# Gated-attention and MoE kernel: first expert weights streamed per token tile through two staging buffers instead of kept resident in SBUF

A Trainium2 kernel in raw Bass, reviewed for correctness before it was run.

## The reference

~~~python
import numpy as np
import jax
import jax.numpy as jnp
def _softmax(x, axis=-1):
    return jax.nn.softmax(x, axis=axis)
def _gelu(x):
    return jax.nn.gelu(x, approximate=True)
def _silu(x):
    return jax.nn.silu(x)
def _sigmoid(x):
    return jax.nn.sigmoid(x)
def _layernorm(x, axis=-1, eps=1e-05):
    m = jnp.mean(x, axis=axis, keepdims=True)
    v = jnp.var(x, axis=axis, keepdims=True)
    return (x - m) / jnp.sqrt(v + eps)
def _scatter_add(tgt, idx, src, axis=0):
    return tgt.at[idx].add(src)
def _segment_sum(src, seg, n):
    return jax.ops.segment_sum(src, seg, n)
kernel_name = 'mk_flamingo_gated_d1_seqx_r4_8d9d30'
def setup_inputs(seed: int=0):
    np.random.seed(seed)
    _w = jnp.asarray
    def _rec_inputs():
        import jax
        import jax.numpy as jnp
        _rk = jax.random.key(seed)
        x = -0.0005207 + 1.001 * jax.random.normal(jax.random.fold_in(_rk, 1), (2, 1024, 256), jnp.float32)
        _lenS = 1024 - jax.random.randint(jax.random.fold_in(_rk, 7), (2,), 0, max(1, 1024 // 4) + 1, jnp.int32)
        _lenS2 = 77 - jax.random.randint(jax.random.fold_in(_rk, 8), (2,), 0, max(1, 77 // 4) + 1, jnp.int32)
        _ctx_1024P = jax.random.normal(jax.random.fold_in(_rk, 12), (2, 16, 256), jnp.float32)
        _ctx_1024c = jax.random.dirichlet(jax.random.fold_in(_rk, 512), 0.3 * jnp.ones((16,), jnp.float32), (2, 77))
        _ctx_1024t = jnp.einsum('bsk,bkd->bsd', _ctx_1024c, _ctx_1024P)
        _ctx_1024t = _ctx_1024t * jax.lax.rsqrt(jnp.mean(jnp.square(_ctx_1024t)) + 1e-12) * 0.953939
        ctx_1024 = 0.00191187 + 0.999416 * (_ctx_1024t + 0.3 * jax.random.normal(jax.random.fold_in(_rk, 612), (2, 77, 256), jnp.float32))
        _validS = jnp.arange(1024)[None, :] < _lenS[:, None]
        _validS2 = jnp.arange(77)[None, :] < _lenS2[:, None]
        _causal = jnp.tril(jnp.ones((1024, 1024), dtype=bool))
        mask_BxS_ff1 = jnp.where(jnp.ones((2, 1024), dtype=bool), 1.0, 0.0).astype(jnp.float32)
        mask_BxS2_ik0 = jnp.where(jnp.broadcast_to(_validS2[:, :], (2, 77)), 0, 1).astype(jnp.int32)
        _g = jax.random.normal(jax.random.fold_in(_rk, 9001), (2, 1), jnp.float32)
        _g = jnp.sign(_g) * jnp.maximum(jnp.abs(_g), 1.0) + (_g == 0) * 1.0
        g_xattn = _g[0]
        g_ffn = _g[1]
        return (x, ctx_1024, mask_BxS_ff1, mask_BxS2_ik0, g_xattn, g_ffn)
    x, ctx_1024, mask_BxS_ff1, mask_BxS2_ik0, g_xattn, g_ffn = _rec_inputs()
    def _L0_xattn_setup():
        import jax, jax.numpy as jnp
        import numpy as np
        B, F, T, D = (8, 64, 32, 256)
        NEG = -1e+30
        key = jax.random.key(seed)
        ks = jax.random.split(key, 10)
        s = 1.0 / np.sqrt(D)
        return {'features': jax.random.normal(ks[0], (B, F, D), jnp.float32), 'masks': jnp.ones((B, F), jnp.float32), 'textual_features': jax.random.normal(ks[1], (B, T, D), jnp.float32), 'q_masks': jax.random.randint(ks[2], (B, T), 0, 2, jnp.int32), 'Ws': jax.random.normal(ks[3], (D, D), jnp.float32) * s, 'W': jax.random.normal(ks[4], (D, D), jnp.float32) * s, 'w': jax.random.normal(ks[5], (D, 1), jnp.float32) * s, 'b': jax.random.normal(ks[6], (1, D), jnp.float32) * s, 'Wcw': jax.random.normal(ks[7], (1, D), jnp.float32) * s, 'bcw': jnp.zeros((1,), jnp.float32), 'Wcb': jax.random.normal(ks[8], (1, D), jnp.float32) * s, 'bcb': jnp.zeros((1,), jnp.float32)}
    _L0_xattn_all = _L0_xattn_setup()
    _L0_xattn_in = {k: v for k, v in _L0_xattn_all.items() if k in ('Ws', 'W', 'w', 'b', 'Wcw', 'bcw', 'Wcb', 'bcb')}
    del _L0_xattn_all
    def _L0_ffn_setup():
        import jax, jax.numpy as jnp
        import numpy as np
        B, S, D, E, K = (4, 512, 256, 8, 2)
        H = 4 * D
        key = jax.random.key(seed)
        k0, k1, k2, k3 = jax.random.split(key, 4)
        x = jax.random.normal(k0, (B, S, D), dtype=jnp.float32)
        router_w = jax.random.normal(k1, (E, D), dtype=jnp.float32) * 0.02
        w1 = jax.random.normal(k2, (E, H, D), dtype=jnp.float32) * 0.02
        w2 = jax.random.normal(k3, (E, D, H), dtype=jnp.float32) * 0.02
        return {'x': x, 'router_w': router_w, 'w1': w1, 'w2': w2}
    _L0_ffn_all = _L0_ffn_setup()
    _L0_ffn_in = {k: v for k, v in _L0_ffn_all.items() if k in ('router_w', 'w1', 'w2')}
    del _L0_ffn_all
    return {'x': x, 'ctx_1024': ctx_1024, 'mask_BxS_ff1': mask_BxS_ff1, 'mask_BxS2_ik0': mask_BxS2_ik0, 'g_xattn': g_xattn, 'g_ffn': g_ffn, 'L0_xattn_Ws': _L0_xattn_in['Ws'], 'L0_xattn_W': _L0_xattn_in['W'], 'L0_xattn_w': _L0_xattn_in['w'], 'L0_xattn_b': _L0_xattn_in['b'], 'L0_xattn_Wcw': _L0_xattn_in['Wcw'], 'L0_xattn_bcw': _L0_xattn_in['bcw'], 'L0_xattn_Wcb': _L0_xattn_in['Wcb'], 'L0_xattn_bcb': _L0_xattn_in['bcb'], 'L0_ffn_router_w': _L0_ffn_in['router_w'], 'L0_ffn_w1': _L0_ffn_in['w1'], 'L0_ffn_w2': _L0_ffn_in['w2']}
def reference(x, ctx_1024, mask_BxS_ff1, mask_BxS2_ik0, g_xattn, g_ffn, L0_xattn_Ws, L0_xattn_W, L0_xattn_w, L0_xattn_b, L0_xattn_Wcw, L0_xattn_bcw, L0_xattn_Wcb, L0_xattn_bcb, L0_ffn_router_w, L0_ffn_w1, L0_ffn_w2):
    import jax
    import jax.numpy as jnp
    def _L0_xattn_ref(features, masks, textual_features, q_masks, Ws, W, w, b, Wcw, bcw, Wcb, bcb):
        import jax, jax.numpy as jnp
        import numpy as np
        B, F, T, D = (8, 64, 32, 256)
        NEG = -1e+30
        txt_proj = jnp.einsum('btd,de->bte', textual_features, Ws)
        feat_proj = jnp.einsum('bfd,de->bfe', features, W)
        h = jnp.tanh(txt_proj[:, None, :, :] + feat_proj[:, :, None, :] + b[None, None, :, :][..., 0, :])
        rho = jnp.einsum('bftd,d->bft', h, w[:, 0])
        qm = q_masks.astype(jnp.float32)
        rho = rho + (1.0 - qm)[:, None, :] * NEG
        att = jax.nn.softmax(rho, axis=-1)
        txt_h = jnp.einsum('bft,btd->bfd', att, textual_features)
        w_s = jnp.tanh(jnp.einsum('bfd,od->bfo', txt_h, Wcw) + bcw)
        b_s = jnp.tanh(jnp.einsum('bfd,od->bfo', txt_h, Wcb) + bcb)
        return w_s * features + b_s
    def _L0_ffn_ref(x, router_w, w1, w2):
        import jax, jax.numpy as jnp
        import numpy as np
        B, S, D, E, K = (4, 512, 256, 8, 2)
        H = 4 * D
        b, s, d = x.shape
        e = router_w.shape[0]
        logits = jnp.einsum('bsd,ed->bse', x, router_w)
        probs = jax.nn.softmax(logits, axis=-1)
        topk_vals, topk_idx = jax.lax.top_k(probs, K)
        x_flat = x.reshape(b * s, d)
        vals = topk_vals.reshape(b * s, K)
        idx = topk_idx.reshape(b * s, K)
        out = jnp.zeros_like(x_flat)
        for eid in range(e):
            w = jnp.sum(jnp.where(idx == eid, vals, jnp.zeros((), x.dtype)), axis=-1)
            h = jax.nn.gelu(x_flat @ w1[eid].T, approximate=False)
            y = h @ w2[eid].T
            out = out + w[:, None] * y
        return out.reshape(b, s, d)
    x = x + jnp.tanh(g_xattn[0]) * _L0_xattn_ref(_layernorm(x, axis=-1), mask_BxS_ff1, ctx_1024, mask_BxS2_ik0, L0_xattn_Ws, L0_xattn_W, L0_xattn_w, L0_xattn_b, L0_xattn_Wcw, L0_xattn_bcw, L0_xattn_Wcb, L0_xattn_bcb)
    x = x + jnp.tanh(g_ffn[0]) * _L0_ffn_ref(_layernorm(x, axis=-1), L0_ffn_router_w, L0_ffn_w1, L0_ffn_w2)
    return x
_drawn_inputs = setup_inputs
def setup_inputs(seed=0):
    import zlib
    import numpy as np
    out = dict(_drawn_inputs(seed))
    spreads = {}
    factors = {'L0_xattn_b': 8.0, 'L0_ffn_router_w': 2.678}
    for name, (base, spread) in spreads.items():
        noise = np.random.default_rng([zlib.crc32(name.encode()), seed]).standard_normal(out[name].shape)
        drawn = base * np.exp(spread * noise) if base else spread * noise
        out[name] = jnp.asarray(drawn.astype(out[name].dtype))
    for name, factor in factors.items():
        out[name] = (out[name] * factor).astype(out[name].dtype)
    return out
~~~

## The kernel before

This version passed the check below.

Parts that the change does not touch are left out, as marked.

~~~python
from contextlib import ExitStack
import concourse.bass as bass
from concourse import mybir
ALU = mybir.AluOpType
ACT = mybir.ActivationFunctionType
AX = mybir.AxisListType
F32 = mybir.dt.float32
I32 = mybir.dt.int32
U32 = mybir.dt.uint32
P = 128
B, S, D, T = 2, 1024, 256, 77
E, H = 8, 1024
DC, HC = D // P, H // P
NTOK = B * S
QT = 512
NQ, TPQ = NTOK // QT, QT // P
CG = 4
RS = -(-T // CG)
TP = RS * CG
NBLK = RS * DC
HB = 4
NEG = 1e30
FILL = -3e38
EPS = 1e-5
def full_tiles(n):
    return -(-(2 * n * QT - E * (P - 1)) // P)
MAX_TILES = (2 * NTOK + E * (P - 1)) // P
FQ = 4
FC = 6
TA = 1 + 2 * FQ
TB = TA + FC
TABLE_TILES = (FQ - 1, FQ, FQ, TB - 3 * FQ)
SURE = 0
for _n, _q in zip(TABLE_TILES, (1, 2, 3, 3)):
    SURE = min(SURE + _n, full_tiles(_q))
NT_LAST = MAX_TILES - SURE
TE = TB + NT_LAST
CAP = NTOK + P
NFILL = TE - 1 - 2 * NTOK // P
NROWS = E * CAP + NFILL * P
META = 1 + E
ROW = D + META
S_LINKS = 27
P_LINKS = 1
R_LINKS = 11
def in_register(eng, value):
    return value if isinstance(value, int) else eng.to_reg(value)
class Link:
    def __init__(self, eng, sem, base):
        self.eng, self.sem, self.base, self.n = eng, sem, base, 0
    def __call__(self, ins, first=None):
        self.n += 1
        ins.then_inc(self.sem, 1)
        value = self.base + self.n
        if first:
            value = in_register(self.eng, value)
            self.eng.wait_ge(*first)
        self.eng.wait_ge(self.sem, value)
def flamingo_moe(nc, x, ctxT, mask, columns, scalars, Ws, W, router, w1, w2, out):
    with ExitStack() as ctx:
        def sb(name, shape, dt=F32):
            return ctx.enter_context(nc.sbuf_tensor(name, shape, dt))
        def sem(name):
            return ctx.enter_context(nc.semaphore(name))
        w1_sb = sb("w1_sb", [P, E, DC, H])
        w2_sb = sb("w2_sb", [P, E, HC, D])
        featT = sb("featT", [P, DC, NQ, QT])
        hbuf = sb("hbuf", [P, HB, CG, QT])
        x_res = sb("x_res", [P, TPQ, D])
        x2T = sb("x2T", [P, DC, QT])
        rows = sb("rows", [P, TPQ, ROW])
        W_sb = sb("W_sb", [P, DC, D])
        sc = sb("sc", [P, TPQ, TP])
        tmp = sb("tmp", [P, 2, TPQ, TP])
        rhoT = tmp[:].rearrange("p a t c -> p (a t c)")[:, 0:QT]
        ident = sb("ident", [P, P])
        before = sb("before", [P, P])
        ones = sb("ones", [P, P])
        wpad = sb("wpad", [P, DC, 64])
        txtb = sb("txtb", [P, DC, B, TP])
        cwb = sb("cwb", [P, B, 2, TP])
        mneg = sb("mneg", [P, B, TP])
        cols = sb("cols", [P, 4, DC])
        rT = sb("rT", [P, DC, E])
        gs = sb("gs", [P, 4])
        tg = sb("tg", [P, 2])
        negh = sb("negh", [P, TPQ])
        stats = sb("stats", [P, TPQ, 6])
        mv = sb("mv", [P, NTOK // P, 2])
        var = sb("var", [P, TPQ])
        rstd = sb("rstd", [P, NTOK // P])
        stats2 = sb("stats2", [P, TPQ, 6])
        mv2 = sb("mv2", [P, TPQ, 2])
        var2 = sb("var2", [P, TPQ])
        rstd2 = sb("rstd2", [P, TPQ])
        mx = sb("mx", [P, TPQ])
        den = sb("den", [P, TPQ])
        ws = sb("ws", [P, 2, TPQ])
        wt = sb("wt", [P, 2, TPQ])
        ab = sb("ab", [P, 3, TPQ])
# ... lines 101 to 122 left out
        tabf = sb("tabf", [P, 3, NT_LAST])
        tab_e = sb("tab_e", [P, TE], I32)
        tab_r = sb("tab_r", [P, TE], I32)
        pad_r = sb("pad_r", [P, E], I32)
# ... lines 127 to 140 left out
        scratch = nc.dram_tensor("row_scratch", [NROWS, ROW], F32, kind="Internal").ap()
        def bank(name, n=1):
            return ctx.enter_context(nc.psum_tensor(name, [P, n * 512], F32))
# ... lines 144 to 153 left out
        W_in = sem("W_in")
        w_in = sem("w_in")
        fill_in = sem("fill_in")
        pads_in = sem("pads_in")
# ... lines 158 to 162 left out
        p_link = sem("p_link")
        mv_ok = sem("mv_ok")
        s_link = sem("s_link")
        r_link = sem("r_link")
        var1_ok = sem("var1_ok")
        rstd1_ok = sem("rstd1_ok")
        xn_ok = sem("xn_ok")
        xnT_ps_ok = sem("xnT_ps_ok")
        xnT_sb_ok = sem("xnT_sb_ok")
        feat_ps_ok = sem("feat_ps_ok")
        feat_sb_ok = sem("feat_sb_ok")
        sum_ok = sem("sum_ok")
        h_ok = sem("h_ok")
        h_used = sem("h_used")
        rhoT_ok = sem("rhoT_ok")
        rho_ps_ok = sem("rho_ps_ok")
        shifted_ok = sem("shifted_ok")
        exp_ok = sem("exp_ok")
        ws_ok = sem("ws_ok")
        wt_ok = sem("wt_ok")
        xres_in = sem("xres_in")
        x1_ok = sem("x1_ok")
        x1_out = sem("x1_out")
        rstd2_ok = sem("rstd2_ok")
        x2_ok = sem("x2_ok")
        x2T_ps_ok = sem("x2T_ps_ok")
        x2T_sb_ok = sem("x2T_sb_ok")
        lg_ps_ok = sem("lg_ps_ok")
        pick_ok = sem("pick_ok")
        rexp_ok = sem("rexp_ok")
        count_ps_ok = sem("count_ps_ok")
        rows_ok = sem("rows_ok")
        scattered = sem("scattered")
        table_ok = sem("table_ok")
        xs_in = [sem("xs_in0"), sem("xs_in1")]
        xsT_ps_ok = sem("xsT_ps_ok")
        xsT_ok = sem("xsT_ok")
        h_ps_ok = sem("h_ps_ok")
        hg_ok = sem("hg_ok")
        hT_ps_ok = sem("hT_ps_ok")
        hT_ok = sem("hT_ok")
        meta_ok = sem("meta_ok")
        y_ps_ok = sem("y_ps_ok")
        y_ok = sem("y_ok")
        added = sem("added")
        N_CONST = 4
        POOL_CONSTS = 11
        DVE_CONSTS = 5
        x_rows = x.rearrange("b s d -> (b s) d").rearrange("(t p) d -> p t d", p=P)
        out_rows = out.rearrange("(t p) d -> p t d", p=P)
        PE_P = {13 * k + d: (k + 1, s) for k in range(NQ - 1)
                for d, s in ((1, "turn"), (4, "project0"), (6, "project1"))}
        DVE_P = {13 * k + d: (k + 1, s) for k in range(NQ - 1)
                 for d, s in ((0, "stats"), (3, "norm"), (6, "turned"), (9, "projected0"), (11, "projected1"))}
        PE_S = {0: "turn_scores", 13: "turn_x2", 15: "logits", 18: "count"}
        ACT_S = {6: "exp", 8: "tanh", 19: "exp_router"}
        DVE_S = {5: "mask", 8: "gates", 10: "x1", 12: "stats", 14: "x2", 17: "x2T", 20: "top2",
                 22: "place", 24: "table"}
        def steps(**at):
            table = {k: (m, name) for name, ks in at.items() for m, k in enumerate(ks)}
            assert len(table) == FQ * len(at)
            return table
        PE_F = steps(up0=(4, 11, 19, 29), up1=(5, 12, 20, 30), down0=(7, 14, 22, 32), down1=(8, 15, 23, 33),
                     turn_h=(9, 17, 25, 35))
        PE_X = {6: 0, 13: 1, 27: 2, 31: 3}
        LATE = 2
        ACT_F = steps(gelu0=(6, 13, 21, 31), gelu1=(7, 14, 22, 32))
        DVE_F = steps(x=(10, 17, 30, 35), meta=(9, 16, 27, 36), y=(12, 19, 28, 37), h=(14, 21, 29, 39))
        DIRECT = (range(0, NBLK, 3), range(30), range(27))
        def summed(q, k):
            n = CG if k // DC < RS - 1 else T - CG * (RS - 1)
            return n, n - (1 if n == CG and k in DIRECT[q if isinstance(q, int) else -1] else 0)
        def tile(q, m):
            return FQ * (q - 2) + 1 + m, (1 + m) % 2, FQ // 2 * (q - 2) + (m + 2) // 2
        def tile_at(i):
            return i, i % 2, (i + 1) // 2
        def tile_pair(n, u):
            return TB + 2 * n + u, (TB + u) % 2, n + (TB + u + 1) // 2
        PAIRS = (TE - 1 - TB) // 2
        assert (TE - 1 - TB) % 2 == 0 and FQ % 2 == 0
        block = ctx.enter_context(nc.Block())
        @block.sync
        def _(sp):
            sp.dma_start(xp, x_rows[:, 0:TPQ, :]).then_inc(x_in, 16)
            sp.dma_start(Ws_sb, Ws.rearrange("(c p) e -> p c e", p=P)).then_inc(text_in, 16)
            sp.dma_start(ctx_sb.rearrange("p c (b t) -> p (c b) t", b=B)[:, :, 0:T], ctxT).then_inc(text_in, 16)
            sp.dma_start(cols[:], columns).then_inc(consts_in, 16)
            sp.dma_start(W_sb[:], W.rearrange("(c p) e -> p c e", p=P)).then_inc(W_in, 16)
            sp.dma_start(mask_i[:, :, 0:T], mask.partition_broadcast(P)).then_inc(consts_in, 16)
            sp.dma_start(gs[:], scalars.partition_broadcast(P)).then_inc(consts_in, 16)
            sp.dma_start(rT[:], router).then_inc(consts_in, 16)
            for q in range(1, NQ):
                sp.wait_ge(xn_ok, q)
                sp.dma_start(xp, x_rows[:, TPQ * q:TPQ * (q + 1), :]).then_inc(x_in, 16)
            for e in range(E):
                sp.dma_start(w1_sb[:, e], w1[:, e]).then_inc(w_in, 16)
                sp.dma_start(w2_sb[:, e], w2[:, e]).then_inc(w_in, 16)
            sp.wait_ge(pool_const, POOL_CONSTS)
            for n in range(NFILL):
                r0 = E * CAP + n * P
                sp.dma_start(scratch[r0:r0 + P, :], pad[:]).then_inc(fill_in, 16)
            def res_load(q, first=False):
                if first:
                    sp.wait_ge(setup_ps, 4)
                else:
                    sp.wait_ge(x1_out, 16 * q)
                    sp.wait_ge(x2_ok, q)
                sp.dma_start(x_res[:], x_rows[:, bass.ds(TPQ * q, TPQ), :]).then_inc(xres_in, 16)
            def x1_store(q):
                sp.wait_ge(x1_ok, q + 1)
                sp.dma_start(out_rows[:, bass.ds(TPQ * q, TPQ), :], x_res[:]).then_inc(x1_out, 16)
            def settled(q, tables):
                tables, rows_there, x1_there = (in_register(sp, n) for n in (
                    tables, 16 * 2 * TPQ * (q + 1), 16 * (q + 1)))
                sp.wait_ge(table_ok, tables)
                sp.wait_ge(scattered, rows_there)
                sp.wait_ge(x1_out, x1_there)
            def xs_load(i, par, half):
                if not (isinstance(i, int) and i == 1):
                    sp.wait_ge(meta_ok, i - 1)
                r = sp.value_load(tab_r[0:1, bass.ds(i, 1)], min_val=0, max_val=NROWS - P)
                sp.dma_start(xs[:, par, :], scratch[bass.ds(r, P), :]).then_inc(xs_in[par], 16)
            res_load(0, first=True)
            x1_store(0)
            sp.wait_ge(fill_in, 16 * NFILL)
            settled(0, 1)
            xs_load(*tile_at(1))
            with sp.Fori(2, NQ) as q:
                res_load(q - 1)
                xs_load(*tile(q, 1))
                x1_store(q - 1)
                xs_load(*tile(q, 2))
                settled(q - 1, q)
                xs_load(*tile(q, 3))
                xs_load(*tile(q, 4))
            res_load(NQ - 1)
            xs_load(*tile_at(TA + 1))
            xs_load(*tile_at(TA + 2))
            x1_store(NQ - 1)
            sp.wait_ge(table_ok, NQ)
            for i in range(TA + 3, TB):
                xs_load(*tile_at(i))
            sp.wait_ge(table_ok, NQ + 1)
            for e in range(E):
                r = sp.value_load(pad_r[0:1, e:e + 1], min_val=0, max_val=NROWS - P)
                sp.dma_start(scratch[bass.ds(r, P), :], pad[:]).then_inc(pads_in, 16)
            sp.wait_ge(pads_in, 16 * E)
            settled(NQ - 1, NQ + 1)
            xs_load(*tile_at(TB))
            xs_load(*tile_at(TB + 1))
            with sp.Fori(0, PAIRS - 1) as n:
                xs_load(*tile_pair(n + 1, 0))
                xs_load(*tile_pair(n + 1, 1))
            xs_load(*tile_at(TE - 1))
            sp.wait_ge(x1_out, 16 * NQ)
        @block.gpsimd
        def _(pool):
            g = nc.gpsimd
# ... lines 321 to 333 left out
            g.memset(pad[:], 0.0).then_inc(pool_const, 1)
            g.memset(tab_e[:, 0:1], 0).then_inc(pool_const, 1)
            pool.wait_ge(pool_const, 9)
            g.iota(pad[:, D:D + 1].bitcast(I32), pattern=[[0, 1]], base=NTOK,
# ... lines 338 to 346 left out
            def scatter(q):
                count = in_register(pool, q + 1)
                pool.wait_ge(pool_const, POOL_CONSTS)
                pool.wait_ge(rows_ok, count)
                for t in range(TPQ):
                    for k in range(2):
                        g.indirect_dma_start(
                            out=scratch, out_offset=bass.IndirectOffsetOnAxis(ap=slot[:, k, t:t + 1], axis=0),
                            in_=rows[:, t, :], in_offset=None).then_inc(scattered, 16)
            def add(i, par, half):
                y_count, add_count = in_register(pool, i + 2), in_register(pool, 16 * (i + 1))
                pool.wait_ge(pool_const, POOL_CONSTS)
                pool.wait_ge(y_ok, y_count)
                pool.wait_ge(added, add_count)
                g.indirect_dma_start(
                    out=out, out_offset=bass.IndirectOffsetOnAxis(ap=meta[:, par, 0:1].bitcast(I32), axis=0),
                    in_=y_sb[:], in_offset=None, compute_op=ALU.add).then_inc(added, 16)
            root(0)
            scatter(0)
            with pool.Fori(2, NQ) as q:
                add(*tile(q, -1))
                root(q - 1)
                add(*tile(q, 0))
                scatter(q - 1)
                add(*tile(q, 1))
                add(*tile(q, 2))
            for i in range(TA, TB):
                add(*tile_at(i - 1))
# ... lines 375 to 385 left out
        def _(act):
# ... lines 387 to 389 left out
            def tanh_block(q, k, bb):
# ... lines 391 to 395 left out
                for j in range(m, n):
                    ins = s.activation(hbuf[:, k % HB, j, :], featT[:, c, bass.ds(q, 1), :].rearrange("p o t -> p (o t)"),
                                       ACT.Tanh, bias=txtb[:, c, bb, CG * r + j:CG * r + j + 1])
                ins.then_inc(h_ok, 1)
# ... lines 400 to 413 left out
            def quarter(q, bb, settling, tiles):
                for k in range(NBLK):
                    tanh_block(q, k, bb)
                    if settling and k in ACT_S:
                        settle(ACT_S[k], q - 1)
                    if tiles and k in ACT_F:
                        m, step = ACT_F[k]
                        gelu(tile(q, m)[0], int(step[-1]))
            quarter(0, 0, False, False)
            quarter(1, 0, True, False)
# ... lines 424 to 441 left out
        def _(pe):
            t = nc.tensor
            pe.wait_ge(text_in, 16 * 2)
            pe.wait_ge(dve_const, 2)
            for e in range(DC):
                for c in range(DC):
# ... lines 448 to 450 left out
            def gate_projections():
                pe.wait_ge(dve_const, DVE_CONSTS)
                for k in range(2):
                    for c in range(DC):
# ... lines 455 to 457 left out
            def prepare(step, q):
                if step == "turn":
                    pe.wait_ge(xn_ok, q + 1)
                    for c in range(DC):
                        if q:
                            pe.wait_ge(feat_sb_ok, DC * (q - 1) + c + 1)
                        for n in range(TPQ):
                            ins = t.transpose(misc[c][:, n * P:(n + 1) * P], xn[:, n, c * P:(c + 1) * P], ident[:])
                        ins.then_inc(xnT_ps_ok, 1)
                else:
                    if q == 0:
                        pe.wait_ge(W_in, 16)
                    e = int(step[-1])
                    pe.wait_ge(xnT_sb_ok, DC * (q + 1))
                    for c in range(DC):
                        ins = t.matmul(misc[e][:], W_sb[:, c, e * P:(e + 1) * P], xnT[:, c, :],
                                       start=(c == 0), stop=(c == DC - 1))
                    ins.then_inc(feat_ps_ok, 1)
            def rho_block(q, k):
                r, c = k // DC, k % DC
                pe.wait_ge(h_ok, NBLK * q + k + 1)
                n = CG if r < RS - 1 else T - CG * (RS - 1)
                for j in range(n):
                    last = r == RS - 1 or (r == RS - 2 and j >= T - CG * (RS - 1))
                    ins = t.matmul(rho[32 * j:32 * j + 32, :], wpad[:, c, 31 - r:63 - r], hbuf[:, k % HB, j, :],
                                   start=(k == 0), stop=(last and c == DC - 1), skip_group_check=True)
                ins.then_inc(h_used, 1)
            def settle(step, q):
                if step == "turn_scores":
                    pe.wait_ge(rhoT_ok, q + 1)
                    for n in range(TPQ):
                        ins = t.transpose(misc[0][:, n * P:(n + 1) * P], rhoT[:, n * P:(n + 1) * P], ident[:])
                    ins.then_inc(rho_ps_ok, 1)
                elif step == "turn_x2":
                    pe.wait_ge(x2_ok, q + 1)
                    for c in range(DC):
                        for n in range(TPQ):
                            ins = t.transpose(misc[c][:, n * P:(n + 1) * P], rows[:, n, c * P:(c + 1) * P], ident[:])
                        ins.then_inc(x2T_ps_ok, 1)
                elif step == "logits":
                    pe.wait_ge(x2T_sb_ok, DC * (q + 1))
                    for n in range(TPQ):
                        for c in range(DC):
                            ins = t.matmul(misc[0][:, n * E:(n + 1) * E], x2T[:, c, n * P:(n + 1) * P],
                                           rT[:, c, :], start=(c == 0), stop=(c == DC - 1))
                    ins.then_inc(lg_ps_ok, 1)
                elif step == "count":
                    pe.wait_ge(pick_ok, q + 1)
                    m = pick[:, 2].rearrange("p t e -> p (t e)")
                    t.matmul(misc[1][:, 0:TPQ * E], before[:], m, start=True, stop=True)
                    t.matmul(misc[1][:, TPQ * E:2 * TPQ * E], ones[:], m, start=True,
                             stop=True).then_inc(count_ps_ok, 1)
            def turn_x(i, par, half, late=False):
                pe.wait_ge(xs_in[par], 16 * half)
                if late:
                    pe.wait_ge(hT_ok, 2 * i)
                elif not (isinstance(i, int) and i == 1):
                    pe.wait_ge(hT_ok, 2 * (i - 1))
                for c in range(DC):
                    ins = t.transpose(xsT_ps[:, c * P:(c + 1) * P], xs[:, par, c * P:(c + 1) * P], ident[:])
                ins.then_inc(xsT_ps_ok, 1)
            def up(i, c2, e):
                pe.wait_ge(xsT_ok, i)
                for c in range(DC):
                    ins = t.matmul(h_ps[:, 512 * c2:512 * (c2 + 1)], xsT[:, c, :],
                                   w1_sb[:, bass.ds(e, 1), c, 512 * c2:512 * (c2 + 1)],
                                   start=(c == 0), stop=(c == DC - 1))
                ins.then_inc(h_ps_ok, 1)
            def down(i, half, e):
                if half == 0:
                    pe.wait_ge(hT_ok, 2 * (i + 1))
                    pe.wait_ge(y_ok, i + 1)
                for c in range(HC // 2 * half, HC // 2 * (half + 1)):
                    ins = t.matmul(y_ps, hgT[:, c, :], w2_sb[:, bass.ds(e, 1), c, :],
                                   start=(c == 0), stop=(c == HC - 1))
                if half == 1:
                    ins.then_inc(y_ps_ok, 1)
            def turn_h(i, x_before=True):
                if x_before:
                    pe.wait_ge(xsT_ok, i + 1)
                for c2 in range(2):
                    pe.wait_ge(hg_ok, 2 * (i - 1) + c2 + 1)
                    for c in range(HC // 2 * c2, HC // 2 * (c2 + 1)):
                        ins = t.transpose(hT_ps[:, c * P:(c + 1) * P], hg[:, c * P:(c + 1) * P], ident[:])
                    ins.then_inc(hT_ps_ok, 1)
            def expert(i):
                return pe.value_load(tab_e[0:1, bass.ds(i, 1)], min_val=0, max_val=E - 1)
            def quarter(q, preparing, settling, tiles):
                if settling:
                    pe.wait_ge(rhoT_ok, q)
                for k in range(NBLK):
                    rho_block(q, k)
                    if preparing and k in PE_P:
                        prepare(PE_P[k][1], PE_P[k][0])
                    if settling and k in PE_S:
                        settle(PE_S[k], q - 1)
                    if k in PE_X and (tiles or settling and k == max(PE_X)):
                        turn_x(*tile(q, PE_X[k] + 1), late=(PE_X[k] == LATE))
                    if tiles and k in PE_F:
                        m, step = PE_F[k]
                        i = tile(q, m)[0]
                        if step in ("up0", "up1"):
                            up(i, int(step[-1]), expert(i))
                        elif step in ("down0", "down1"):
                            down(i - 1, int(step[-1]), expert(i - 1))
                        else:
                            turn_h(i, x_before=(m != LATE))
            def step(this, following, mid=lambda: None, late=lambda: None):
                i = this[0]
                e = expert(i)
                up(i, 0, e)
                up(i, 1, e)
                mid()
                if following:
                    turn_x(*following)
                e = expert(i - 1)
                down(i - 1, 0, e)
                down(i - 1, 1, e)
                late()
                turn_h(i, bool(following))
            pe.wait_ge(setup_sb, DC)
            prepare("turn", 0)
            prepare("project0", 0)
            prepare("project1", 0)
            gate_projections()
            quarter(0, True, False, False)
            pe.wait_ge(feat_sb_ok, DC * NQ)
            quarter(1, False, True, False)
            pe.wait_ge(w_in, 16 * 2 * E)
            with pe.Fori(2, NQ) as q:
                quarter(q, False, True, True)
            settle("turn_scores", NQ - 1)
            for i in range(TA, TB):
                if i == TA + 2:
                    settle("turn_x2", NQ - 1)
                    step(tile_at(i), tile_at(i + 1), mid=lambda: settle("logits", NQ - 1),
                         late=lambda: settle("count", NQ - 1))
                else:
                    step(tile_at(i), tile_at(i + 1))
            with pe.Fori(0, PAIRS) as n:
                step(tile_pair(n, 0), tile_pair(n, 1))
                step(tile_pair(n, 1), tile_pair(n, 2))
            step(tile_at(TE - 1), None)
            e = expert(TE - 1)
            down(TE - 1, 0, e)
            down(TE - 1, 1, e)
        @block.vector
        def _(dve):
            v = nc.vector
            loaded = (consts_in, 16 * N_CONST)
            v.memset(wpad[:], 0.0).then_inc(dve_const, 1)
            ctx4 = ctx_sb.rearrange("p c (b t) -> p (c b) t", b=B)
            v.memset(ctx4[:, :, T:TP], 0.0).then_inc(dve_const, 1)
            v.memset(mneg[:, :, T:TP], FILL).then_inc(dve_const, 1)
            def constants():
                dve.wait_ge(consts_in, 16 * N_CONST)
                dve.wait_ge(dve_const, 1)
                for c in range(DC):
                    v.tensor_copy(wpad[:, c, 31:32], cols[:, 0, c:c + 1])
                v.tensor_scalar(mneg[:, :, 0:T], mask_i[:, :, 0:T], 1.0, NEG, ALU.subtract,
                                ALU.mult).then_inc(dve_const, 1)
                dve.wait_ge(pool_const, POOL_CONSTS)
                for k in range(2):
                    for c in range(DC):
# ... lines 622 to 637 left out
            def prepare(step, q):
# ... lines 639 to 660 left out
                else:
                    e = int(step[-1])
                    dve.wait_ge(feat_ps_ok, DC * q + e + 1)
                    v.tensor_copy(featT[:, e, q, :], misc[e][:]).then_inc(feat_sb_ok, 1)
            def sum_block(q, k, bb):
                r, c = k // DC, k % DC
                if k >= HB:
                    dve.wait_ge(h_used, NBLK * q + k + 1 - HB)
                elif not (isinstance(q, int) and q == 0):
                    dve.wait_ge(h_used, NBLK * q + k + 1 - HB)
                for j in range(summed(q, k)[1]):
                    ins = v.tensor_scalar(hbuf[:, k % HB, j:j + 1, :], featT[:, c, bass.ds(q, 1), :],
                                          txtb[:, c, bb, CG * r + j:CG * r + j + 1], None, ALU.add)
                ins.then_inc(sum_ok, 1)
            def settle(step, q, bb, link, fresh=False):
# ... lines 676 to 682 left out
                elif step == "mask":
                    dve.wait_ge(rho_ps_ok, q + 1)
                    scores = misc[0][:].rearrange("p (n j r) -> p n r j", n=TPQ, j=CG)[:, :, 0:RS, :]
                    m = wide(mneg[:, bb if isinstance(bb, int) else bass.ds(bb, 1), :].rearrange(
                        "p (r j) -> p r j" if isinstance(bb, int) else "p o (r j) -> p (o r) j", j=CG), TPQ, 1)
                    link(v.tensor_tensor(sc[:].rearrange("p n (r j) -> p n r j", j=CG), scores, m, ALU.add))
                    link(v.tensor_reduce(mx[:], sc[:], AX.X, ALU.max))
                    v.tensor_tensor(sc[:], sc[:], wide(mx[:], TP), ALU.subtract).then_inc(shifted_ok, 1)
                elif step == "gates":
                    dve.wait_ge(exp_ok, q + 1)
                    v.tensor_reduce(den[:], sc[:], AX.X, ALU.add)
                    for k in range(2):
                        cw = cwb[:, bb, k, :] if isinstance(bb, int) else cwb[:, bass.ds(bb, 1), k, :].rearrange(
                            "p o t -> p (o t)")
                        ins = v.tensor_tensor(tmp[:, k], sc[:], wide(cw, TPQ, 1), ALU.mult)
# ... lines 698 to 702 left out
                elif step == "x1":
# ... lines 704 to 706 left out
                    link(v.tensor_scalar(wt[:], wt[:], tg[:, 0:1], None, ALU.mult))
                    link(v.tensor_tensor(ab[:, 0, :], wt[:, 0, :], rstd[:, bass.ds(TPQ * q, TPQ)], ALU.mult))
                    v.tensor_scalar(ab[:, 1, :], ab[:, 0, :], 1.0, None, ALU.add)
                    link(v.tensor_tensor(ab[:, 2, :], ab[:, 0, :], mv[:, bass.ds(TPQ * q, TPQ), 0], ALU.mult))
                    link(v.tensor_tensor(ab[:, 2, :], wt[:, 1, :], ab[:, 2, :], ALU.subtract))
                    for n in range(TPQ):
# ... lines 713 to 723 left out
                elif step == "x2":
                    dve.wait_ge(rstd2_ok, q + 1)
                    if not fresh:
                        dve.wait_ge(scattered, 16 * 2 * TPQ * q)
                    for n in range(TPQ):
# ... lines 729 to 750 left out
                elif step == "place":
# ... lines 752 to 756 left out
                    v.scalar_tensor_tensor(rows[:, :, D + 1:ROW], dl[:], tg[:, 1:2], wide(zs[:], E),
                                           ALU.mult, ALU.mult)
                    v.tensor_copy(rows[:, :, D].bitcast(I32), tokid[:, bass.ds(TPQ * q, TPQ)])
                    dve.wait_ge(count_ps_ok, q + 1)
                    for n in range(TPQ):
# ... lines 762 to 774 left out
            def table(nth, first, n, full=True):
# ... lines 776 to 789 left out
                link(v.tensor_reduce(tabf[:, 0:2, 0:n], ind[:, :, 0:n, :], AX.X, ALU.add))
                v.tensor_scalar(tab_e[:, bass.ds(first, n)], tabf[:, 0, 0:n], float(E - 1), None, ALU.min)
                link(v.scalar_tensor_tensor(tabf[:, 2, 0:n], iotan[:, 0:n], worked[:, 0:1], tabf[:, 1, 0:n],
                                            ALU.add, ALU.subtract))
                link(v.tensor_scalar(tabf[:, 2, 0:n], tabf[:, 2, 0:n], float(P), None, ALU.mult))
                link(v.scalar_tensor_tensor(tab_r[:, bass.ds(first, n)], tabf[:, 0, 0:n], float(CAP), tabf[:, 2, 0:n],
                                            ALU.mult, ALU.add))
                if not full:
                    link(v.tensor_tensor(pad_r[:], region[:], cum[:, 0, :], ALU.add))
                else:
# ... lines 800 to 802 left out
            def turned_x(i):
                dve.wait_ge(xsT_ps_ok, i)
                v.tensor_copy(xsT[:].rearrange("p c k -> p (c k)"), xsT_ps).then_inc(xsT_ok, 1)
            def y_out(i, par):
                dve.wait_ge(y_ps_ok, i + 1)
                dve.wait_ge(added, 16 * (i + 1))
                dve.wait_ge(meta_ok, i + 1)
                e = dve.value_load(tab_e[0:1, bass.ds(i, 1)], min_val=0, max_val=E - 1)
                v.tensor_scalar(y_sb[:], y_ps, meta[:, par, bass.ds(e + 1, 1)], None, ALU.mult).then_inc(y_ok, 1)
            def keep_meta(i, par):
                dve.wait_ge(added, 16 * i)
                v.tensor_copy(meta[:, par, :], xs[:, par, D:ROW]).then_inc(meta_ok, 1)
            def turned_h(i):
                for c2 in range(2):
                    dve.wait_ge(hT_ps_ok, 2 * (i - 1) + c2 + 1)
                    v.tensor_copy(hgT[:].rearrange("p c k -> p (c k)")[:, 512 * c2:512 * (c2 + 1)],
                                  hT_ps[:, 512 * c2:512 * (c2 + 1)]).then_inc(hT_ok, 1)
            EMPTY = 30
            def quarter(q, bb, preparing, settling, tiles):
                dve.wait_ge(feat_sb_ok, DC * NQ if not preparing else 1)
                link = Link(dve, s_link, S_LINKS * (q - 1))
                for k in range(NBLK):
                    if k == 3 and settling:
                        settle("scores_out", q - 1, 0, link)
                    sum_block(q, k, bb)
                    if preparing and k == 0:
                        prepare("projected1", 0)
                        dve.wait_ge(feat_sb_ok, DC)
                    if preparing and k == 4:
                        gate_projections()
                    if preparing and k in DVE_P:
                        prepare(DVE_P[k][1], DVE_P[k][0])
                    if settling and k in DVE_S:
                        fresh = isinstance(q, int) and q == 1
                        if DVE_S[k] != "table":
                            settle(DVE_S[k], q - 1, 0 if fresh else q - 2, link, fresh)
                        else:
                            table(q - 1, 1 + (FQ - 1 if not fresh else 0) + (FQ * (q - 2) if not fresh else 0),
                                  TABLE_TILES[0] if fresh else FQ)
                    if settling and not tiles and k == EMPTY:
                        v.memset(hgT[:, 0:HC // 2, :], 0.0).then_inc(hT_ok, 1)
                        v.memset(hgT[:, HC // 2:, :], 0.0).then_inc(hT_ok, 1)
                        v.memset(y_sb[:], 0.0).then_inc(y_ok, 1)
                    if settling and not tiles and k in DVE_F and DVE_F[k] == (FQ - 1, "x"):
                        turned_x(1)
                    if tiles and k in DVE_F:
                        m, step = DVE_F[k]
                        i, par, _ = tile(q, m)
                        if step == "x":
                            turned_x(i + 1)
                        elif step == "meta":
                            keep_meta(i, par)
                        elif step == "y":
                            y_out(i - 1, 1 - par)
                        else:
                            turned_h(i)
# ... lines 859 to 868 left out
            link = Link(dve, s_link, S_LINKS * (NQ - 1))
            def step(i, par, following=True, before=(), middle=(), behind=()):
                for s in before:
                    settle(s, NQ - 1, 1, link)
                if following:
                    turned_x(i + 1)
                keep_meta(i, par)
                for s in middle:
                    settle(s, NQ - 1, 1, link)
                if isinstance(i, int) and i == TA + 1:
                    table(NQ - 1, 3 * FQ, TABLE_TILES[3])
                turned_h(i)
                y_out(i - 1, 1 - par)
                for s in behind:
                    settle(s, NQ - 1, 1, link)
# ... lines 884 to 894 left out
def kernel(**inputs):
# ... lines 896 to 901 left out
    laid = {
# ... lines 903 to 908 left out
        "router": a["L0_ffn_router_w"].T.reshape(DC, P, E).transpose(1, 0, 2),
        "w1": a["L0_ffn_w1"].transpose(2, 0, 1).reshape(DC, P, E, H).transpose(1, 2, 0, 3),
        "w2": a["L0_ffn_w2"].transpose(2, 0, 1).reshape(HC, P, E, D).transpose(1, 2, 0, 3),
    }
    nc = bacc.Bacc("TRN2", target_bir_lowering=False, num_devices=1, dynamic_dma_scratch_size=8192)
    arrays, args = {}, []
    for name, v in laid.items():
        v = np.ascontiguousarray(v)
        arrays["in_" + name] = v
        args.append(nc.dram_tensor("in_" + name, v.shape, mybir.dt.from_np(v.dtype), kind="ExternalInput").ap())
    out = nc.dram_tensor("out_0", (NTOK + P, D), F32, kind="ExternalOutput").ap()
# ... lines 920 to 923 left out
~~~

## The change

The version before keeps all eight experts' first-layer weights in SBUF, 64 KiB per partition. This version keeps only two staging slots of 8 KiB per partition each, chosen by tile parity. The sync engine reads each tile's expert from `tab_e` and loads that expert's `w1` slice beside the tile's rows, and TensorE takes the slice from the slot instead of indexing by expert. A per-slot semaphore tells TensorE that the weights have landed, and `hT_ok` tells the sync engine that a slot may be overwritten.

~~~diff
--- before.py
+++ after.py
@@ -61,9 +61,9 @@
         def sb(name, shape, dt=F32):
             return ctx.enter_context(nc.sbuf_tensor(name, shape, dt))
         def sem(name):
             return ctx.enter_context(nc.semaphore(name))
-        w1_sb = sb("w1_sb", [P, E, DC, H])
+        w1_st = sb("w1_st", [P, 2, DC, H])
         w2_sb = sb("w2_sb", [P, E, HC, D])
         featT = sb("featT", [P, DC, NQ, QT])
         hbuf = sb("hbuf", [P, HB, CG, QT])
         x_res = sb("x_res", [P, TPQ, D])
@@ -194,8 +194,9 @@
         rows_ok = sem("rows_ok")
         scattered = sem("scattered")
         table_ok = sem("table_ok")
         xs_in = [sem("xs_in0"), sem("xs_in1")]
+        w1_in = [sem("w1_in0"), sem("w1_in1")]
         xsT_ps_ok = sem("xsT_ps_ok")
         xsT_ok = sem("xsT_ok")
         h_ps_ok = sem("h_ps_ok")
         hg_ok = sem("hg_ok")
@@ -254,9 +255,8 @@
             for q in range(1, NQ):
                 sp.wait_ge(xn_ok, q)
                 sp.dma_start(xp, x_rows[:, TPQ * q:TPQ * (q + 1), :]).then_inc(x_in, 16)
             for e in range(E):
-                sp.dma_start(w1_sb[:, e], w1[:, e]).then_inc(w_in, 16)
                 sp.dma_start(w2_sb[:, e], w2[:, e]).then_inc(w_in, 16)
             sp.wait_ge(pool_const, POOL_CONSTS)
             for n in range(NFILL):
                 r0 = E * CAP + n * P
@@ -281,8 +281,12 @@
                 if not (isinstance(i, int) and i == 1):
                     sp.wait_ge(meta_ok, i - 1)
                 r = sp.value_load(tab_r[0:1, bass.ds(i, 1)], min_val=0, max_val=NROWS - P)
                 sp.dma_start(xs[:, par, :], scratch[bass.ds(r, P), :]).then_inc(xs_in[par], 16)
+                e = sp.value_load(tab_e[0:1, bass.ds(i, 1)], min_val=0, max_val=E - 1)
+                if not (isinstance(i, int) and i <= 2):
+                    sp.wait_ge(hT_ok, 2 * (i - 1))
+                sp.dma_start(w1_st[:, par], w1[:, bass.ds(e, 1)].rearrange("p o c m -> p (o c) m")).then_inc(w1_in[par], 16)
             res_load(0, first=True)
             x1_store(0)
             sp.wait_ge(fill_in, 16 * NFILL)
             settled(0, 1)
@@ -515,13 +519,15 @@
                     pe.wait_ge(hT_ok, 2 * (i - 1))
                 for c in range(DC):
                     ins = t.transpose(xsT_ps[:, c * P:(c + 1) * P], xs[:, par, c * P:(c + 1) * P], ident[:])
                 ins.then_inc(xsT_ps_ok, 1)
-            def up(i, c2, e):
-                pe.wait_ge(xsT_ok, i)
+            def up(i, par, count, c2):
+                if c2 == 0:
+                    pe.wait_ge(w1_in[par], 16 * count)
+                    pe.wait_ge(xsT_ok, i)
                 for c in range(DC):
                     ins = t.matmul(h_ps[:, 512 * c2:512 * (c2 + 1)], xsT[:, c, :],
-                                   w1_sb[:, bass.ds(e, 1), c, 512 * c2:512 * (c2 + 1)],
+                                   w1_st[:, par, c, 512 * c2:512 * (c2 + 1)],
                                    start=(c == 0), stop=(c == DC - 1))
                 ins.then_inc(h_ps_ok, 1)
             def down(i, half, e):
                 if half == 0:
@@ -554,20 +560,19 @@
                     if k in PE_X and (tiles or settling and k == max(PE_X)):
                         turn_x(*tile(q, PE_X[k] + 1), late=(PE_X[k] == LATE))
                     if tiles and k in PE_F:
                         m, step = PE_F[k]
-                        i = tile(q, m)[0]
+                        i, par, count = tile(q, m)
                         if step in ("up0", "up1"):
-                            up(i, int(step[-1]), expert(i))
+                            up(i, par, count, int(step[-1]))
                         elif step in ("down0", "down1"):
                             down(i - 1, int(step[-1]), expert(i - 1))
                         else:
                             turn_h(i, x_before=(m != LATE))
             def step(this, following, mid=lambda: None, late=lambda: None):
-                i = this[0]
-                e = expert(i)
-                up(i, 0, e)
-                up(i, 1, e)
+                i, par, count = this
+                up(i, par, count, 0)
+                up(i, par, count, 1)
                 mid()
                 if following:
                     turn_x(*following)
                 e = expert(i - 1)
@@ -582,9 +587,9 @@
             gate_projections()
             quarter(0, True, False, False)
             pe.wait_ge(feat_sb_ok, DC * NQ)
             quarter(1, False, True, False)
-            pe.wait_ge(w_in, 16 * 2 * E)
+            pe.wait_ge(w_in, 16 * E)
             with pe.Fori(2, NQ) as q:
                 quarter(q, False, True, True)
             settle("turn_scores", NQ - 1)
             for i in range(TA, TB):
~~~

## The check

The check is the build for the chip, then a run in the instruction-level simulator with its race detector on. The run must end, and the outputs must be finite and agree with the reference within bounds. The ways it can end:

A. it passes
B. a data race: two accesses to the same memory (SBUF, PSUM or DRAM) that nothing orders, a PSUM bank conflict among them
C. a semaphore race: a wait that different increments can meet, or an increment or clear that is not ordered with a wait and can change what the wait sees
D. deadlock or hang: instructions wait on each other for ever, whether the build finds the cycle, the simulator stops, or the run times out
E. NaN or inf turns up in an output or on the way
F. wrong values: finite, but they differ from the reference by more than the check allows
G. a read of memory that was never written or still holds another tile's data, or an access out of bounds
H. the build refuses the kernel: no space, an operand or instruction that the hardware rules do not allow, or a check of the builder such as low-precision accumulation
I. the chip stops the program with an error

## The review, before the run

**Reuse of `w1_st[par]`.** This is the riskiest part. The writer is the SP DMA for tile i, and the reader is `up(i, ...)` on PE.
- The DMA for tile i overwrites what tile i-2 used, behind `sp.wait_ge(hT_ok, 2 * (i - 1))`.
- `hT_ok` gets 2 from the `hgT` memsets in quarter 1, then 2 per `turned_h`. After `turned_h(j)` it is 2(j+1), so the wait means `turned_h(i-2)` is done.
- That follows PE's `turn_h(i-2)`, which waits for `hg_ok`. ACT's gelu raises `hg_ok` after both halves of `up(i-2)`. The matmul reads are therefore finished.
- The skip for `i <= 2` applies only to Python ints, so in practice to tile 1. Tile 2 comes from the loop as a symbolic value and waits for 2, which the memsets at `EMPTY` supply.

**Arrival.** `up` waits `w1_in[par] >= 16 * count`, and `count` is the third field of the tile tuple.
- In `tile`, i=1,2,3,4 give 1,1,2,2. `tile_at` gives (i+1)//2. `tile_pair` with TB=15 gives n+8, n+8, n+9. All equal the number of loads into that parity.
- Only one DMA per `w1_in` semaphore is ever in flight: the next one is ordered after the `up` that waited for the last. No partial counts mix.
- The wait now sits only in the `c2 == 0` half. The second half follows in PE order, so dropping its `xsT_ok` wait is safe.

**`w_in`.** Eight `w2` DMAs remain, totalling 128. PE waits for `16 * E` = 128.

**Deadlock.** SP now blocks longer inside `xs_load`, so the question is whether `turned_h(i-2)` needs anything that SP issues later.
- `xs_load(tile(q,1))` waits for DVE k=39 of the previous quarter. PE needs that weight at k=11.
- `tile(q,2)` waits for DVE k=14, needed at PE k=19.
- `tile(q,3)` waits for k=21, already behind the table at k=24, needed at k=29.
- `tile(q,4)` waits for k=29, needed at k=4 of the next quarter.
- The row DMA is issued before the new wait, so `turn_x(i)` is not held by its own tile's weight wait.
- `x1_store(q-1)` and `res_load` move later at most. No DVE, ACT or Pool step before those points needs them.
- After the loop, `xs_load(11)` holds `x1_store(3)` until `turned_h(9)`. That needs no `x1_out`; `settled(3, ...)` before tile 15 does.
- `xs_load(14)` holds the pads until `turned_h(12)`. Tiles up to 14 are loaded by then and PE needs tile 15 only in step 14. No cycle.

**`tab_e` on SP.** The columns come from the same `table` call as `tab_r`, written before `tab_r` and so before the last table work.
- Columns 1–3, 4–7, 8–11, 12–14 and the rest are covered by `table_ok` 1 to 5. SP already waits for these before using `tab_r`.
- Later tables write other columns. The value is limited to E-1, so even empty tiles fetch a valid expert.

**Shapes and layout.** `w1` is laid out (P, E, DC, H). `w1[:, bass.ds(e, 1)]` is [P,1,2,1024], and merging `(o c)` gives [P,2,1024], the shape of `w1_st[:, par]`. `par` is a Python int in every tuple. The matmul's moving operand is [128,512] fp32, with one bank per output half. A dynamic DRAM offset on dim 1 is already used by `x_rows` and `out_rows`.

**Space.** SBUF falls by 48 KiB per partition, and two semaphores are added.

**PSUM and numerics.** `h_ps` reuse, start flags and sums are unchanged. Every matmul sees the same weight values as before.

**Last tiles.** SP issues 15, 16, then pairs up to 40, then 41 (TE=42, PAIRS=13). PE consumes exactly those tiles.

**Least trust.** The added SP wait on `hT_ok` between loads deserves the least trust, because it serialises stores and pads behind expert progress. The numbers above close it.

Chances: A 89%, B 3%, C 1%, D 3%, E 0.5%, F 1%, G 0.5%, H 2%, I 0%.

Forecast: A.

## The result

The version passed the check. It also gave the right result on a Trainium2 chip.

## Why

The result is a clean pass: no race, no hang, values right, and right on a Trainium2 chip as well. No run with a part left out is shown, so what follows rests on the code and that one result.

**Overwriting a staging slot.** In load order, SP waits `sp.wait_ge(hT_ok, 2 * (i - 1))` and then writes `w1_st[:, par]`, which tile i-2 last used.
- The two memsets of `hgT` give `hT_ok` its first 2, and each `turned_h` adds 2. After `turned_h(j)` the value is 2(j+1), so the wait stands for `turned_h(i-2)`.
- `turned_h(i-2)` needs `hT_ps_ok` from PE's `turn_h(i-2)`, which needs `hg_ok`, raised by the gelu after `up(i-2)`. The gelu's own lines are left out.
- The readers of the old weights have therefore finished.

A wait for `2 * (i - 2)` would stand for `turned_h(i-3)`. PE issues `turn_h(i-3)` before `up(i-2)`, so that wait alone would not prove the old weights read; in the quarter loop the load would then rest on SP's other waits, such as `settled` before `tile(q, 3)`, and on the order of DVE and PE (not run). A wait for `2 * (i + 1)` would ask for `turned_h(i)`, which needs the very weights SP has not yet sent: a hang (not run).

**Arrival of the weights.** `pe.wait_ge(w1_in[par], 16 * count)` uses the third field of the tile tuple, the same count that `turn_x` uses for `xs_in[par]`.
- Tiles 1, 2, 3, 4 give 1, 1, 2, 2, the number of loads into that slot so far.
- The next load into a slot is ordered after the `up` that waited for the last one, so one semaphore never counts two transfers in flight. The DMA page of the Trainium skill says that sharing one lets a wait pass early, since engine completions of a later DMA fill the count.
- A single shared `w1_in` for both slots would have had that weakness (not run).

**Cycles through SP.** SP is one queue, so a new wait holds back everything behind it.
- SP, the waiter, stands in the load of tile i. DVE's `turned_h(i-2)`, the holder, needs, of the tile loads, at most the weights of tile i-2 and the rows of tile i-1. SP issued both earlier.
- In the quarter loop, the load of `tile(q, 4)` waits for `turned_h` of m=2 at k=29, while PE wants those weights at k=4 of the next quarter or, after the last trip, in the first step behind the loop.
- After the loop, the load of tile 11 stands before `x1_store(NQ - 1)`, and the load of tile 14 before the pad stores. They wait for `turned_h(9)` and `turned_h(12)`. Nothing shown on that path needs the last `x1_out`, `pads_in` or the row of tile 15.

**The expert number on SP.** `table` writes `tab_e` before `tab_r` in the same call, over the same columns, so the waits on `table_ok` that made `tab_r` safe cover `tab_e`. The columns written are 1–3, 4–7, 8–11, 12–14 and 15–41. The store of `tab_e` takes a minimum with `float(E - 1)`, so a tile with no tokens still names a real expert.

**The remaining counts.** The loop over E now issues eight `w2` loads, 128 in all, and PE waits `16 * E`. Left at `16 * 2 * E`, that wait would ask for 256 and never end (not run). `up` waits only in its first half. The second half follows on PE in program order.

**Not settled.** The lines with the gelu, the increments of `table_ok` and any initial count of `meta_ok` are left out. The runs show that the whole holds, not how much slack each wait has, nor what the extra 1 MiB per tile costs in time.

## On a chip

A simulator pass leaves open how the sixteen DMA engines really finish a transfer; the skill's DMA page says only the full count of 16 means that all data has landed, and the code waits for full multiples on one semaphore per slot. Here the chip run also gave the right result, which closes the question of values for that run. Nothing shown speaks of speed.

## The review in hindsight

The forecast was right. The deciding step was turning `hT_ok` into a tile number: "After `turned_h(j)` it is 2(j+1), so the wait means `turned_h(i-2)` is done", followed by the walk back to PE's reads through `hg_ok`. The second was asking, for each SP load, whether that event needs anything SP issues later, including the tail where the stores and pads stand behind loads.

One line is loose: "`xs_load(tile(q,1))` waits for DVE k=39 of the previous quarter". In the trip q=2 this load is tile 2, and its wait for 2 is met by the memsets at `EMPTY`, k=30 of quarter 1. The review had said so itself under slot reuse. It changes nothing, as either event comes before the quarter that needs the weights.

The chain through the gelu rested on lines that are left out. The review stated it as settled, and the result agrees.

## What to carry to other kernels

When resident weights become a streamed ring, translate the reuse wait into the tile whose readers it proves finished, counting initial increments, and check that it is the tile that last used that slot. Keep one DMA semaphore per slot and order each load after the wait for the last one, so that partial counts of two transfers cannot mix. Then list everything behind the new wait in the issuing queue and check that the awaited event needs none of it, in the prologue, the loop and the tail. Recount every total wait whose DMAs were removed.
